# A change to a kernel

A Trainium2 kernel in Tile for eight cores. Each change is traced through the code before it is run; then its result is given, and at the end why.

## The inputs

From the reference program:

~~~python
kernel_name = 'mk_adj_preln_d4_adj_r2_61312c'
~~~

The reference program's inputs, by name, type and shape, before any split over the cores:

~~~text
x: bfloat16 [8, 1024, 256]
adj: bfloat16 [8, 1024, 1024]
nodemask: bfloat16 [8, 1024]
L0_gnn_Wqk: bfloat16 [256, 512]
L0_gnn_Wv: bfloat16 [256, 256]
L1_gnn_Wq: bfloat16 [256, 256]
L1_gnn_bq: bfloat16 [256]
L1_gnn_Wk: bfloat16 [256, 256]
L1_gnn_bk: bfloat16 [256]
L1_gnn_Wv: bfloat16 [256, 256]
L1_gnn_bv: bfloat16 [256]
L1_gnn_Wo: bfloat16 [256, 256]
L1_gnn_bo: bfloat16 [256]
L2_gnn_W1: bfloat16 [512, 256]
L2_gnn_b1: bfloat16 [512]
L2_gnn_gamma: bfloat16 [512]
L2_gnn_beta: bfloat16 [512]
L2_gnn_W2: bfloat16 [256, 512]
L2_gnn_b2: bfloat16 [256]
L3_gnn_Wq_w: bfloat16 [256, 256]
L3_gnn_Wq_b: bfloat16 [256]
L3_gnn_Wk_w: bfloat16 [256, 256]
L3_gnn_Wk_b: bfloat16 [256]
L3_gnn_Wv_w: bfloat16 [256, 256]
L3_gnn_Wv_b: bfloat16 [256]
~~~

## The kernel

This version passes the check below.

~~~python
from concourse import bass, mybir
from concourse.masks import make_identity
from concourse.replica_groups import get_cc_xor_peer_info
BF = mybir.dt.bfloat16
F32 = mybir.dt.float32
ALU = mybir.AluOpType
ACT = mybir.ActivationFunctionType
AX = mybir.AxisListType
ET = mybir.EngineType
N = 1024
D = 256
P = 128
T = N // P
H = 8
HD = D // H
L1_SCALE = 2.0 * HD ** -0.5
NEG = -3.0e38
EPS = 1e-5
LAG = 8
def input_shard_spec():
    b = ("core_a", "core_b", "hbm")
    return {"x": (b, None, None), "adj": (b, None, None), "nodemask": (b, None)}
def kernel(tc, ins, outs):
    nc = tc.nc
    with (
        tc.sbuf_pool(name="const", bufs=1) as cp,
        tc.sbuf_pool(name="work", bufs=3) as wp,
        tc.sbuf_pool(name="att", bufs=4) as ap_,
        tc.psum_pool(name="psS", bufs=2) as psS,
        tc.psum_pool(name="psB", bufs=4) as psB,
        tc.manual_schedule(engines={ET.PE, ET.Activation, ET.DVE, ET.Pool, ET.SP}),
    ):
        build(tc, nc, ins, outs[0], cp, wp, ap_, psS, psB)
PIECES = tuple((t, 1) for t in range(T))
def build(tc, nc, ins, out, cp, wp, ap_, psS, psB):
    x_in, adj_in, mask_in = ins["x"], ins["adj"], ins["nodemask"]
    V, S, G_, PE, SP = nc.vector, nc.scalar, nc.gpsimd, nc.tensor, nc.sync
    def ps_small(shape, dtype=F32):
        return psB.tile(shape, dtype, name="b")
    S.preload_act_table_set("natural_log_exp_and_others")
    xb = cp.tile([P, T, D], BF, name="xb", tag="t_xb_qT")
    xpm = cp.tile([P, T, D], BF, name="xpm", tag="t_xpm_h2")
    adjT = cp.tile([P, T, N], BF, name="adjT")
    adj = cp.tile([P, T, N], BF, name="adj", tag="t_adj_ev")
    wqkT = cp.tile([P, 4, D], BF, name="wqkT", tag="t_wqk_W1")
    w0 = cp.tile([P, 2, 2 * D], BF, name="w0", tag="t_w0_W2")
    adj_rows = adj_in[0].rearrange("(p t) k -> t p k", t=T)
    xb_src = x_in[0].rearrange("(t p) d -> p t d", p=P)
    SP.dma_start(out=xb[:, 0:4, :], in_=xb_src[:, 0:4, :])
    S.dma_start(out=xb[:, 4:8, :], in_=xb_src[:, 4:8, :])
    mrow = cp.tile([T, P], BF, name="mrow")
    S.dma_start(out=mrow[:], in_=mask_in[0].rearrange("(r p) -> r p", p=P))
    S.dma_start(out=w0[:], in_=ins["L0_gnn_Wqk"][:, :].rearrange("(a p) o -> p a o", p=P))
    for t in range(T):
        SP.dma_start_transpose(out=adjT[:, :, t * P:(t + 1) * P], in_=adj_rows[t])
    SP.dma_start(out=xpm[:], in_=x_in[0].rearrange("(p t) d -> p t d", t=T))
    def wT(name, rows, cols, tag=None):
        t = cp.tile([P, cols // P, rows], BF, name=name + "T", tag=tag or name + "T")
        SP.dma_start_transpose(out=t[:], in_=ins[name][:, :])
        return t
    WkT = wT("L1_gnn_Wk", D, D)
    WqT = wT("L1_gnn_Wq", D, D)
    adj_pm = adj_in[0].rearrange("(p t) k -> p t k", t=T)
    SP.dma_start(out=adj[:, 0:2, :], in_=adj_pm[:, 0:2, :])
    WvT = wT("L1_gnn_Wv", D, D)
    SP.dma_start(out=adj[:, 2:8, :], in_=adj_pm[:, 2:8, :])
    WoT = wT("L1_gnn_Wo", D, D)
    V3T = wT("L3_gnn_Wv_w", D, D)
    epsc = cp.tile([P, 1], F32, name="epsc")
    G_.memset(epsc[:], EPS)
    neghalf = cp.tile([P, 1], F32, name="neghalf")
    G_.memset(neghalf[:], -0.5)
    ident = cp.tile([P, P], BF, name="ident")
    make_identity(nc, ident[:])
    mpm = cp.tile([P, T], BF, name="mpm")
    G_.dma_start(out=mpm[:], in_=mask_in[0].rearrange("(p t) -> p t", t=T))
    vec = cp.tile([22, P], BF, name="vec")
    r = 0
    for v, n in [
        (ins["L1_gnn_bq"], 2), (ins["L1_gnn_bk"], 2), (ins["L1_gnn_bv"], 2),
        (ins["L2_gnn_b1"], 4), (ins["L2_gnn_gamma"], 4), (ins["L2_gnn_beta"], 4),
        (ins["L3_gnn_Wq_b"], 2), (ins["L3_gnn_Wk_b"], 2),
    ]:
        src = v[0, :] if len(v.shape) == 2 else v[:]
        G_.dma_start(out=vec[r:r + n, :], in_=src.rearrange("(r p) -> r p", p=P))
        r += n
    mpmf = cp.tile([P, T], F32, name="mpmf")
    G_.tensor_copy(mpmf[:], mpm[:])
    identf = cp.tile([P, P], F32, name="identf")
    make_identity(nc, identf[:])
    ones_mat = cp.tile([P, P], F32, name="ones_mat")
    G_.memset(ones_mat[:], 1.0)
    mean_mat = cp.tile([P, P], BF, name="mean_mat")
    G_.memset(mean_mat[:], 1.0 / 512)
    hmask = cp.tile([P, 4], F32, name="hmask")
    G_.memset(hmask[:], 0.0)
    for j in range(4):
        G_.memset(hmask[32 * j:32 * j + 32, j:j + 1], 1.0)
    def bc_load(name):
        t = cp.tile([P, D], BF, name=name + "_bc")
        G_.dma_start(out=t[:], in_=ins[name][:].partition_broadcast(P))
        return t
    Wq3 = cp.tile([P, 2, D], BF, name="Wq3")
    Wk3 = cp.tile([P, 2, D], BF, name="Wk3")
    NQ = 4
    qTz = cp.tile([P, 4, 2, NQ * P], BF, name="qTz")
    def rstd(dst, var, scale=1.0):
        S.activation(dst, var, ACT.Ln, bias=epsc[:], scale=scale)
        S.activation(dst, dst, ACT.Exp, scale=-0.5)
    def tr_pair(xn, hT, t, slots, eng="s"):
        ps = ps_small([P, 2, 2 * P], BF)
        for k in range(2):
            for a in range(2):
                PE.transpose(ps[:, a, k * P:(k + 1) * P], xn[:, t + k, a * P:(a + 1) * P], ident[:])
        if not slots:
            if eng == "v":
                V.tensor_scalar_max(hT[:, :, t * P:(t + 2) * P], ps[:], 0.0)
            else:
                S.activation(hT[:, :, t * P:(t + 2) * P], ps[:], ACT.Relu)
            return
        for a in range(2):
            o = hT[:, a, :].rearrange("p (q t) -> p t q", t=T)[:, t:t + 2, :]
            i = ps[:, a, :].rearrange("p (t q) -> p t q", t=2)
            if eng == "v":
                V.tensor_copy(o, i)
            else:
                S.copy(o, i)
    def tr_slot(xn, hT, t, n, eng):
        ps = ps_small([P, 2, n * P], BF)
        for k in range(n):
            for a in range(2):
                PE.transpose(ps[:, a, k * P:(k + 1) * P], xn[:, t + k, a * P:(a + 1) * P], ident[:])
        (V.tensor_copy if eng == "v" else S.copy)(hT[:, :, t * P:(t + n) * P], ps[:])
    def tr_pair_split(xn, hT, t):
        for a in range(2):
            ps = ps_small([P, 2, P], BF)
            for k in range(2):
                PE.transpose(ps[:, k, :], xn[:, t + k, a * P:(a + 1) * P], ident[:])
            o = hT[:, a, :].rearrange("p (q t) -> p t q", t=T)[:, t:t + 2, :]
            (V.tensor_copy if a else S.copy)(o, ps[:])
    def warm(n):
        ps = psS.tile([P, N], F32, name="s")
        for _ in range(n):
            PE.matmul(ps[:, 0:512], ident[:], xb[:, 0:2, :], start=True, stop=True)
    def stats_all(ts, src, mv):
        prev = None
        for t in ts:
            st = wp.tile([P, 6], F32, name="bnst", bufs=6)
            V.bn_stats(st[:], src(t))
            if prev is not None:
                V.bn_aggr(mv[:, prev[0], :], prev[1][:])
            prev = (t, st)
        V.bn_aggr(mv[:, prev[0], :], prev[1][:])
    def neg_mean(eng, nm, mv, rs, ts):
        if eng is V:
            V.scalar_tensor_tensor(nm[:, ts], mv[:, ts, 0], -1.0, rs[:, ts], ALU.mult, ALU.mult)
            return
        for t in range(ts.start, ts.stop):
            eng.tensor_scalar(nm[:, t:t + 1], mv[:, t, 0:1], rs[:, t:t + 1], -1.0, ALU.mult, ALU.mult)
    def relu_ln(dst, src, rs, nm, t):
        S.activation(dst, src, ACT.Relu, bias=nm[:, t:t + 1], scale=rs[:, t:t + 1])
    mv0 = cp.tile([P, T, 2], F32, name="mv0")
    rs0 = cp.tile([P, T], F32, name="rs0")
    xn0 = cp.tile([P, T, D], BF, name="xn0", tag="t_xn")
    hm = cp.tile([P, T, D], BF, name="hm", tag="t_hm_z2")
    h0T = cp.tile([P, 2, N], BF, name="h0T", tag="t_hT")
    nm0 = cp.tile([P, T], F32, name="nm0")
    maskT = cp.tile([P, T], F32, name="maskT")
    def hm0(eng, t):
        eng.tensor_scalar(hm[:, t, :], xn0[:, t, :], 0.0, maskT[:, t:t + 1], ALU.max, ALU.mult)
    def agg_mm(ps, t, js, first, last):
        for j in js:
            PE.matmul(
                ps, adjT[:, j, t * P:(t + 1) * P], hm[:, j, :], start=first and j == js[0], stop=last and j == js[-1]
            )
    def xn_v(t):
        V.tensor_scalar(
            xn0[:, t, :], xb[:, t, :], mv0[:, t, 0:1], rs0[:, t:t + 1], ALU.subtract, ALU.mult
        )
    xbt = lambda t: xb[:, t, :]
    stats_all(range(0, 4), xbt, mv0)
    rstd(rs0[:, 0:4], mv0[:, 0:4, 1])
    mps = ps_small([P, T], BF)
    PE.transpose(mps[:], mrow[:], ident[0:T, 0:T])
    wps = [ps_small([P, 2, D], BF) for _ in range(2)]
    for b in range(4):
        for a in range(2):
            PE.transpose(wps[b // 2][:, b % 2, a * P:(a + 1) * P], w0[:, a, b * P:(b + 1) * P], ident[:])
    stats_all(range(4, 6), xbt, mv0)
    neg_mean(V, nm0, mv0, rs0, slice(0, 4))
    V.tensor_copy(maskT[:], mps[:])
    stats_all(range(6, 8), xbt, mv0)
    for b in range(2):
        V.tensor_copy(wqkT[:, 2 * b:2 * b + 2, :], wps[b][:])
    relu_ln(xn0[:, 0, :], xb[:, 0, :], rs0, nm0, 0)
    relu_ln(xn0[:, 1, :], xb[:, 1, :], rs0, nm0, 1)
    rstd(rs0[:, 4:8], mv0[:, 4:8, 1])
    relu_ln(xn0[:, 2, :], xb[:, 2, :], rs0, nm0, 2)
    relu_ln(xn0[:, 3, :], xb[:, 3, :], rs0, nm0, 3)
    hm0(V, 0)
    hm0(V, 1)
    xn_v(4)
    xn_v(5)
    hm0(V, 4)
    hm0(V, 5)
    xn_v(6)
    hm0(V, 2)
    xn_v(7)
    hm0(V, 6)
    hm0(V, 7)
    hm0(V, 3)
    G_.memset(qTz[:], 0.0)
    G_.dma_start(out=w0[:, :, D:2 * D], in_=ins["L0_gnn_Wv"][:, :].rearrange("(a p) o -> p a o", p=P))
    bo_bc, b2_bc, bv3_bc = bc_load("L1_gnn_bo"), bc_load("L2_gnn_b2"), bc_load("L3_gnn_Wv_b")
    for w, n in ((Wq3, "L3_gnn_Wq_w"), (Wk3, "L3_gnn_Wk_w")):
        G_.dma_start(out=w[:], in_=ins[n][:, :].rearrange("(a p) d -> p a d", p=P))
    HT = cp.tile([P, T, N], BF, name="HT", tag="t_HT_wt3")
    HB = cp.tile([P, T, N], BF, name="HB", tag="t_HB_rr")
    x = cp.tile([P, T, D], F32, name="x")
    wl = cp.tile([P, T], F32, name="wl")
    be = cp.tile([P, T], F32, name="be")
    h0T_s = h0T[:].rearrange("p a (q t) -> p a t q", t=T)
    qts = {}
    warm(3)
    agg0 = psS.tile([P, N], F32, name="s")[:, 0:D]
    tr_pair(xn0, h0T, 0, False)
    agg_mm(agg0, 0, (0, 1), True, False)
    tr_pair(xn0, h0T, 2, False)
    agg_mm(agg0, 0, (4, 5), False, False)
    for a in range(2):
        ps = ps_small([P, D])
        for tb in range(2):
            PE.matmul(
                ps[:], wqkT[:, tb, a * P:(a + 1) * P], wqkT[:, 2 + tb, :], start=tb == 0, stop=tb == 1
            )
        S.copy(w0[:, a, 0:D], ps[:])
    tr_pair(xn0, h0T, 4, False)
    agg_mm(agg0, 0, (2, 6, 7, 3), False, True)
    tr_pair(xn0, h0T, 6, False, "v")
    def q_mm(t):
        ps = ps_small([P, D])
        for a in range(2):
            PE.matmul(ps[:], h0T_s[:, a, t, :], w0[:, a, 0:D], start=a == 0, stop=a == 1)
        qts[t] = wp.tile([P, D], F32, name="qt", tag="qt", bufs=3)
        S.activation(qts[t][:], ps[:], ACT.Copy, scale=mpmf[:, t:t + 1])
    v0 = {}
    def hb(eng, *es):
        for e in es:
            if eng is S:
                S.activation(HB[:, e, :], HT[:, e, :], ACT.Copy, scale=be[:, e:e + 1])
            else:
                eng.tensor_scalar(HB[:, e, :], HT[:, e, :], be[:, e:e + 1], 1.0, ALU.mult, ALU.mult)
    def v_mm(*ts):
        for t in ts:
            if t % 4 == 0:
                v0[t // 4] = psS.tile([P, 4, D], F32, name="s")
            for a in range(2):
                PE.matmul(v0[t // 4][:, t % 4, :], h0T_s[:, a, t, :], w0[:, a, D:2 * D], start=a == 0, stop=a == 1)
    def ht(*es):
        for e in es:
            V.tensor_scalar(
                HT[:, e, :], adjT[:, e, :], 0.0, 0.0, ALU.not_equal, ALU.add, accum_out=be[:, e:e + 1]
            )
    def be_inv(e):
        V.tensor_scalar_max(be[:, e:e + 4], be[:, e:e + 4], 1.0)
        V.reciprocal(be[:, e:e + 4], be[:, e:e + 4])
    agg1 = ps_small([P, D])[:]
    agg_mm(agg1, 1, tuple(range(T)), True, True)
    for t in range(3):
        q_mm(t)
    for t in range(T):
        ps = agg0
        if t == 1:
            ps = agg1
        elif t:
            ps = ps_small([P, D])[:] if t % 2 else psS.tile([P, N], F32, name="s")[:, 0:D]
            agg_mm(ps, t, tuple(range(T)), True, True)
        if t == 2:
            vps = ps_small([P, 22], BF)
            PE.transpose(vps[:], vec[:], ident[0:22, 0:22])
            vT = cp.tile([P, 22], F32, name="vT")
            S.copy(vT[:], vps[:])
        if 2 <= t < T - 1:
            q_mm(t + 1)
        if t == 4:
            hb(S, 2)
        junk = wp.tile([P, D], BF, name="junk", bufs=2)
        V.tensor_tensor_reduce(
            out=junk[:], in0=ps, in1=qts[t][:], scale=1.0 / 16, scalar=0.0,
            op0=ALU.mult, op1=ALU.add, accum_out=wl[:, t:t + 1],
        )
        if t == 1:
            ht(0, 1)
        if t == 2:
            ht(2, 3)
            be_inv(0)
            hb(G_, 0, 1, 3)
        if t in (3, 4):
            ht(2 * t - 2)
            ht(2 * t - 1)
    bqT, bkT, bvT = vT[:, 0:2], vT[:, 2:4], vT[:, 4:6]
    b1T, gamT, betT = vT[:, 6:10], vT[:, 10:14], vT[:, 14:18]
    b3qT = vT[:, 18:20]
    b3b = cp.tile([P, 2], BF, name="b3b")
    G_.tensor_copy(b3b[:], b3qT)
    wmx = cp.tile([P, 1], F32, name="wmx")
    V.reduce_max(wmx[:], wl[:], axis=AX.X)
    be_inv(4)
    hb(V, 7)
    hb(S, 6)
    hb(G_, 4, 5)
    v_mm(0, 1, 2, 3)
    psm = ps_small([P, P])
    PE.matmul(psm[:], wmx[:].to_broadcast([P, P]), identf[:], start=True, stop=True)
    v_mm(4, 5, 6, 7)
    ngm = cp.tile([P, 1], F32, name="ngm")
    V.tensor_reduce(ngm[:], psm[:], axis=AX.X, op=ALU.max, negate=True)
    we = cp.tile([P, T], F32, name="we")
    wes = cp.tile([P, 1], F32, name="wes")
    S.activation(we[:], wl[:], ACT.Exp, bias=ngm[:], scale=1.0, accum_out=wes[:])
    psz = ps_small([P, 1])
    PE.matmul(psz[:], ones_mat[:], wes[:], start=True, stop=True)
    sm = cp.tile([P, T], F32, name="sm")
    rz0 = cp.tile([P, 1], F32, name="rz0")
    V.reciprocal(rz0[:], psz[:])
    V.tensor_scalar_mul(sm[:], we[:], rz0[:])
    Gm = cp.tile([P, T, N], BF, name="Gm")
    left = [N - m * P for m in range(T)]
    def g_bank(*parts, ps=None):
        ps = ps_small([P, 512]) if ps is None else ps
        o = 0
        for n, (m, c0, w) in enumerate(parts):
            for e in range(T):
                PE.matmul(
                    ps[:, o:o + w], HT[:, e, m * P:(m + 1) * P], HB[:, e, c0:c0 + w], start=e == 0, stop=e == T - 1
                )
                if e < T - 1 or n < len(parts) - 1:
                    yield w / 2048
            o += w
        o = 0
        for m, c0, w in parts:
            S.copy(Gm[:, m, c0:c0 + w], ps[:, o:o + w])
            o += w
            left[m] -= w
            if left[m] == 0 and m < T - 1:
                SP.dma_start_transpose(out=Gm[:, m + 1:T, m * P:(m + 1) * P], in_=Gm[:, m, (m + 1) * P:N])
        yield w / 2048
    hn1 = cp.tile([P, T, D], BF, name="hn1", tag="t_xn")
    h1T = cp.tile([P, 2, N], BF, name="h1T", tag="t_hT")
    mv1 = cp.tile([P, T, 2], F32, name="mv1")
    rs1 = cp.tile([P, T], F32, name="rs1")
    nm1 = cp.tile([P, T], F32, name="nm1")
    kT = cp.tile([P, 2, N], BF, name="kT", tag="t_kT")
    qT = cp.tile([P, 2, N], BF, name="qT", tag="t_xb_qT")
    def nat(dst, m, half):
        return dst[:, m, :].rearrange("p (q t) -> p t q", t=T)[:, 4 * half:4 * half + 4, :]
    def proj(W, hT, m, half):
        ps = ps_small([P, 512])
        for a in range(2):
            PE.matmul(
                ps[:].rearrange("p (t q) -> p t q", t=4), W[:, a, m * P:(m + 1) * P], nat(hT, a, half),
                start=a == 0, stop=a == 1,
            )
        return ps
    def k_proj(W, bias, dst, hT, m, half, eng):
        ps = proj(W, hT, m, half)[:].rearrange("p (t q) -> p t q", t=4)
        if eng == "v":
            V.tensor_scalar_add(nat(dst, m, half), ps, bias[:, m:m + 1])
        else:
            S.activation(nat(dst, m, half), ps, ACT.Identity, bias=bias[:, m:m + 1])
    def q_proj(W, bias, dst, hT, m, half, eng):
        ps = proj(W, hT, m, half)
        o = dst[:, m, half * 512:(half + 1) * 512]
        if eng == "v":
            V.tensor_scalar_add(o, ps[:], bias[:, m:m + 1])
        else:
            S.activation(o, ps[:], ACT.Identity, bias=bias[:, m:m + 1])
    def q_strips(j, t, n):
        js = slice(32 * j, 32 * j + 32)
        b = (t % NQ) * P
        G_.dma_start(out=qTz[js, j, :, b:b + n * P], in_=qT[js, :, t * P:(t + n) * P])
    def q_mask(h):
        G_.tensor_scalar(
            qTz[:, h % 4, h // 4, 0:P], qT[:, h // 4, 0:P], hmask[:, h % 4:h % 4 + 1], 1.0, ALU.mult, ALU.mult
        )
    sts = {}
    def s_mm(u):
        t, h = u // H, u % H
        sts[u] = psS.tile([P, N], F32, name="s")
        for half in range(2):
            hs = slice(half * 512, (half + 1) * 512)
            PE.matmul(sts[u][:, hs], qTz[:, h % 4, h // 4, (t % NQ) * P:(t % NQ + 1) * P], kT[:, h // 4, hs], start=True, stop=True)
    bst = {}
    def ln1_add(*ts):
        for k in ts:
            V.scalar_tensor_tensor(
                x[:, k, :], v0[k // 4][:, k % 4, :], sm[:, k:k + 1], xpm[:, k, :], ALU.mult, ALU.add
            )
    def ln1_add_pool(k):
        S.activation(x[:, k, :], v0[k // 4][:, k % 4, :], ACT.Copy, scale=sm[:, k:k + 1])
        G_.tensor_add(x[:, k, :], x[:, k, :], xpm[:, k, :])
    def ln1_hv(*ks):
        for k in ks:
            V.tensor_scalar(hn1[:, k, :], x[:, k, :], mv1[:, k, 0:1], rs1[:, k:k + 1], ALU.subtract, ALU.mult)
        for k in ks:
            V.tensor_scalar_max(hn1[:, k, :], hn1[:, k, :], 0.0)
    def ln1_bn(t):
        for k in (t, t + 1):
            bst[k] = wp.tile([P, 6], F32, name="bnst", bufs=6)
            V.bn_stats(bst[k][:], x[:, k, :])
    def ln1_ag(t):
        for k in (t, t + 1):
            V.bn_aggr(mv1[:, k, :], bst[k][:])
        rstd(rs1[:, t:t + 2], mv1[:, t:t + 2, 1])
    def ln1_h(t):
        neg_mean(G_, nm1, mv1, rs1, slice(t, t + 2))
        for k in (t, t + 1):
            relu_ln(hn1[:, k, :], x[:, k, :], rs1, nm1, k)
    dnc = cp.tile([P, T], F32, name="dnc")
    dnr = cp.tile([P, N], F32, name="dnr")
    dn_ps = []
    def dn_part(t):
        if t == 0:
            dn_ps.append(ps_small([P, T]))
        for e in range(T):
            PE.matmul(
                dn_ps[0][:, t:t + 1], HT[:, e, t * P:(t + 1) * P], adjT[:, e, 0:1], start=e == 0, stop=e == T - 1
            )
    dnw = cp.tile([P, 2, T], F32, name="dnw")
    def dn_col():
        V.tensor_single_scalar(dnw[:, 1, :], dnw[:, 0, :], 0.0, ALU.is_gt)
        V.tensor_scalar_max(dnc[:], dnw[:, 0, :], 1e-37)
        V.reciprocal(dnc[:], dnc[:])
        G_.tensor_mul(dnc[:], dnc[:], dnw[:, 1, :])
    def dn_row(half):
        ps = ps_small([P, 512])
        for k in range(4):
            t = half * 4 + k
            PE.matmul(
                ps[:, k * P:(k + 1) * P], dnc[:, t:t + 1].to_broadcast([P, P]), identf[:], start=True, stop=True
            )
            if k == 3:
                S.copy(dnr[:, half * 512:(half + 1) * 512], ps[:])
            yield 0.26
    M3 = cp.tile([P, 2, D], BF, name="M3")
    b3T = cp.tile([P, 2], F32, name="b3T")
    c1 = cp.tile([P, D], F32, name="c1")
    bvb = cp.tile([P, 2, P], BF, name="bvb")
    G_.tensor_copy(bvb[:], bvT.unsqueeze(2).to_broadcast([P, 2, P]))
    def fold_mm(ps):
        for m in range(2):
            for o in range(2):
                PE.matmul(
                    ps[:, 512 + m * D:512 + (m + 1) * D], Wq3[:, o, m * P:(m + 1) * P], Wk3[:, o, :],
                    start=o == 0, stop=o == 1,
                )
        for a in range(2):
            PE.matmul(ps[:, 0:D], bvb[:, a, :], WoT[:, a, :], start=a == 0, stop=a == 1)
        for m in range(2):
            for o in range(2):
                PE.matmul(
                    ps[:, D + m:D + m + 1], Wk3[:, o, m * P:(m + 1) * P], b3b[:, o:o + 1], start=o == 0, stop=o == 1
                )
    def fold_copy(ps):
        S.copy(c1[:], ps[:, 0:D])
        S.copy(b3T[:], ps[:, D:D + 2])
        S.copy(M3[:], ps[:, 512:1024].rearrange("p (m d) -> p m d", m=2))
    def c1_jobs():
        pool_jobs.append(lambda: G_.tensor_add(c1[:], c1[:], bo_bc[:]))
        for t in range(T):
            pool_jobs.append(lambda t=t: G_.tensor_add(x[:, t, :], x[:, t, :], c1[:]))
    def q_late(m):
        q_proj(WqT, bqT, qT, h1T, m, 1, "s")
        yield 0.5
    for t in range(4, T):
        ln1_add_pool(t)
    g0 = g_bank((0, 0, 512))
    for _ in g0:
        pass
    for t in range(T):
        dn_part(t)
    ln1_add(0, 1)
    ln1_bn(0)
    ln1_add(2)
    ln1_ag(0)
    ln1_add(3)
    ln1_bn(2)
    ln1_h(0)
    ln1_ag(2)
    ln1_bn(4)
    S.copy(dnw[:, 0, :], dn_ps[0][:])
    neg_mean(G_, nm1, mv1, rs1, slice(2, 4))
    ln1_ag(4)
    relu_ln(hn1[:, 2, :], x[:, 2, :], rs1, nm1, 2)
    ln1_bn(6)
    v1 = cp.tile([P, T, H, HD + 1], BF, name="v1", tag="t_v")
    G_.memset(v1[:, :, :, HD:HD + 1], 1.0)
    W2c = cp.tile([P, 4, D + 1], BF, name="W2c")
    gb = cp.tile([P, 2, 4, P], BF, name="gb", tag="t_hm_z2")
    gamb, betb = gb[:, 0], gb[:, 1]
    G_.tensor_copy(betb, betT.unsqueeze(2).to_broadcast([P, 4, P]))
    G_.tensor_scalar_mul(gamb, gamT.unsqueeze(2).to_broadcast([P, 4, P]), 1.0 / 512)
    G_.memset(W2c[:, :, D:D + 1], 1.0 / 512)
    def v_proj(kt2, eng):
        ps = ps_small([P, 2, D])
        for k in range(2):
            for a in range(2):
                PE.matmul(
                    ps[:, k, :], h1T[:, a, (2 * kt2 + k) * P:(2 * kt2 + k + 1) * P], WvT[:, a, :], start=a == 0, stop=a == 1
                )
        o, i = v1[:, 2 * kt2:2 * kt2 + 2, :, 0:HD], ps[:].rearrange("p k (h d) -> p k h d", h=H)
        if eng == "v":
            at(now[0] + 1, V.tensor_copy, o, i)
        else:
            S.copy(o, i)
    ln1_ag(6)
    relu_ln(hn1[:, 3, :], x[:, 3, :], rs1, nm1, 3)
    ln1_hv(4, 5)
    ln1_hv(6, 7)
    tr_pair(hn1, h1T, 0, True, "v")
    fold = psS.tile([P, N], F32, name="s")
    fold_mm(fold)
    warm(2)
    tr_pair(hn1, h1T, 2, True)
    warm(1)
    tr_pair(hn1, h1T, 4, True)
    warm(1)
    tr_pair_split(hn1, h1T, 6)
    k_proj(WkT, bkT, kT, h1T, 0, 0, "s")
    k_proj(WkT, bkT, kT, h1T, 0, 1, "s")
    fold_copy(fold)
    ps = proj(WqT, h1T, 0, 0)
    for h in range(4):
        V.tensor_scalar(
            qTz[:, h, 0, 0:P], ps[:, 0:P], bqT[:, 0:1], hmask[:, h:h + 1], ALU.add, ALU.mult
        )
    S.activation(qT[:, 0, 0:512], ps[:], ACT.Identity, bias=bqT[:, 0:1])
    s_mm(0)
    s_mm(1)
    dn_col()
    q_proj(WqT, bqT, qT, h1T, 1, 0, "s")
    k_proj(WkT, bkT, kT, h1T, 1, 0, "s")
    W1T = wT("L2_gnn_W1", 2 * D, D, "t_wqk_W1")
    W2T = wT("L2_gnn_W2", D, 2 * D, "t_w0_W2")
    wt = cp.tile([P, 2, D], F32, name="wt")
    w2g = {}
    def w2_col(hb_, step):
        if step == 0:
            w2g[hb_] = wp.tile([P, D], F32, name="w2g", tag="qt", bufs=3)
            G_.tensor_scalar_mul(w2g[hb_][:], W2T[:, hb_, :], gamT[:, hb_:hb_ + 1])
        else:
            G_.tensor_sub(W2c[:, hb_, 0:D], w2g[hb_][:], wt[:, 0, :])
    def w2_fold():
        ps = ps_small([P, 2, D])
        for k, l in ((0, gamb), (1, betb)):
            for hb_ in range(4):
                PE.matmul(ps[:, k, :], l[:, hb_, :], W2T[:, hb_, :], start=hb_ == 0, stop=hb_ == 3)
            if k:
                S.copy(wt[:], ps[:])
                for hb_ in range(4):
                    slow_jobs.insert(2 * hb_, lambda hb_=hb_: w2_col(hb_, 0))
                    slow_jobs.insert(2 * hb_ + 1, lambda hb_=hb_: w2_col(hb_, 1))
            yield 0.52
    h2 = cp.tile([P, T, D], BF, name="h2", tag="t_xpm_h2")
    mv2 = cp.tile([P, T, 2], F32, name="mv2")
    rs2 = cp.tile([P, T, 2], F32, name="rs2")
    pts, ptTs, pvs, pbank, tmp = {}, {}, {}, {}, {}
    def unit(u):
        t = u // H
        prod = ap_.tile([P, N], F32, name="prod")
        mx = wp.tile([P, 2], F32, name="mx", bufs=6)
        V.tensor_tensor_reduce(
            out=prod[:], in0=sts[u][:], in1=adj[:, t, :], scale=L1_SCALE, scalar=NEG,
            op0=ALU.mult, op1=ALU.max, accum_out=mx[:, 0:1],
        )
        G_.tensor_scalar(mx[:, 1:2], mx[:, 0:1], -1.0, 1.0, ALU.mult, ALU.mult)
        if u % 2 == 0:
            pts[u // 2] = ap_.tile([P, 2, N], BF, name="pt", bufs=3)
        pt = pts[u // 2]
        S.activation(pt[:, u % 2, :], prod[:], ACT.Exp, bias=mx[:, 1:2], scale=1.0)
        if u % 2 and u < NU - 1:
            ptT = ap_.tile([P, 16, P], BF, name="ptT", bufs=4)
            ptTs[u // 2] = ptT
            SP.dma_start_transpose(out=ptT[:], in_=pt[:].rearrange("p a k -> p (a k)"))
    def pv_unit(u):
        t, h = u // H, u % H
        if h == 0:
            pbank[t] = ps_small([P, 512])
            pvs[t] = pbank[t][:, 0:H * (HD + 1)].rearrange("p (h d) -> p h d", h=H)
        ptT = ptTs[u // 2]
        for kb in range(T):
            PE.matmul(
                pvs[t][:, h], ptT[:, (u % 2) * T + kb, :], v1[:, kb, h, :], start=kb == 0, stop=kb == T - 1
            )
    def late(t):
        return t >= T - 3
    def fin_r(t):
        rz = wp.tile([P, H], F32, name="rz")
        V.reciprocal(rz[:], pvs[t][:, :, HD])
        tmp[t] = rz
    def fin_a(t):
        if t >= T - 2:
            fin_r(t)
        rz = tmp[t]
        ctx = wp.tile([P, D], BF, name="ctx")
        V.tensor_tensor(
            ctx[:].rearrange("p (h d) -> p h d", h=H), pvs[t][:, :, 0:HD],
            rz[:].unsqueeze(2).to_broadcast([P, H, HD]), op=ALU.mult,
        )
        tmp[t] = ctx
    def fin_b(t):
        ctx = tmp[t]
        cps = pbank[t][:, 384:512].bitcast(BF).rearrange("p (a q) -> p a q", a=2)
        for a in range(2):
            PE.transpose(cps[:, a, :], ctx[:, a * P:(a + 1) * P], ident[:])
        ctxT = wp.tile([P, 2, P], BF, name="ctxT")
        S.copy(ctxT[:], cps)
        tmp[t] = ctxT
    def fin_c(t):
        ctxT = tmp[t]
        ops = pbank[t][:, 0:D]
        for a in range(2):
            PE.matmul(ops, ctxT[:, a, :], WoT[:, a, :], start=a == 0, stop=a == 1)
        tmp[t] = ops
    def fin_c2(t):
        V.tensor_tensor(x[:, t, :], tmp[t], x[:, t, :], op=ALU.add)
    def fin_d(t):
        st = wp.tile([P, 6], F32, name="bnst", bufs=6)
        V.bn_stats(st[:], x[:, t, :])
        tmp[t] = st
    def fin_e(t):
        V.bn_aggr(mv2[:, t, :], tmp[t][:])
        r0 = rs2[:, t, 0:1]
        if late(t):
            rstd(r0, mv2[:, t, 1:2])
        else:
            pool_jobs.append(lambda: pool_rstd(t))
            for k in range(2):
                pool_jobs.append(lambda k=k: pool_h2(t, k))
            slow_jobs.append(lambda: fin_g(t))
            slow_jobs.append(lambda: fin_h(t))
    def pool_rstd(t):
        r0 = rs2[:, t, 0:1]
        G_.tensor_scalar(r0, mv2[:, t, 1:2], 1.0, EPS, ALU.mult, ALU.add)
        G_.tensor_tensor(r0, r0, neghalf[:], op=ALU.pow)
        G_.tensor_scalar(rs2[:, t, 1:2], mv2[:, t, 0:1], -1.0, 1.0, ALU.mult, ALU.mult)
    def pool_h2(t, step):
        if step == 0:
            G_.tensor_scalar(h2[:, t, :], x[:, t, :], rs2[:, t, 1:2], rs2[:, t, 0:1], ALU.add, ALU.mult)
        else:
            G_.tensor_scalar_max(h2[:, t, :], h2[:, t, :], 0.0)
    def fin_f1(t):
        tmp[t] = wp.tile([P, D], F32, name="xc", tag="qt", bufs=3)
        V.tensor_scalar(tmp[t][:], x[:, t, :], mv2[:, t, 0:1], 0.0, ALU.subtract, ALU.max)
    def fin_f2(t):
        V.tensor_scalar_mul(h2[:, t, :], tmp[t][:], rs2[:, t, 0:1])
    def fin_g(t):
        G_.tensor_add(x[:, t, :], x[:, t, :], h2[:, t, :])
    def fin_h(t):
        G_.tensor_add(x[:, t, :], x[:, t, :], b2_bc[:])
    NU = T * H
    jobs = {}
    pool_jobs, slow_jobs = [], []
    def at(u, fn, *args):
        jobs.setdefault(u, []).append((fn, args))
    fills = [g_bank((0, 512, 512)), g_bank((1, 128, 512))]
    fills += [g_bank((1, 640, 384), (3, 896, 128)), q_late(0), q_late(1), dn_row(0), g_bank((2, 256, 512)), dn_row(1)]
    fills += [g_bank((2, 768, 256), (6, 768, 256)), w2_fold(), g_bank((3, 384, 512)), g_bank((4, 512, 512))]
    fills += [g_bank((5, 640, 384), (7, 896, 128))]
    def q_strip_job(*args):
        pool_jobs.append(lambda: q_strips(*args))
    ended = [-9, -9]
    cur = []
    credit = [0.0]
    def fill(u, budget):
        credit[0] = min(credit[0] + budget, max(budget, 0.5))
        while credit[0] > 0:
            if not cur:
                if not fills or u < ended[-2] + 4:
                    return
                cur.append(fills.pop(0))
            c = next(cur[0], None)
            if c is None:
                ended.append(u)
                cur.clear()
            else:
                credit[0] -= c
    now = [0]
    at(0, k_proj, WkT, bkT, kT, h1T, 1, 1, "s")
    for h, u in ((4, 1), (5, 1), (6, 2), (7, 3)):
        at(u, q_mask, h)
    for n in range(4):
        at(n + 3, v_proj, n, "vsss"[n])
    for j in range(4):
        at(3, q_strip_job, j, 1, 1)
        at(7, q_strip_job, j, 2, 2)
        at(24, q_strip_job, j, 4, 2)
        at(33, q_strip_job, j, 6, 2)
    at(8, c1_jobs)
    room = [0.38] * (NU + 16)
    for t in range(T - 1):
        last = t * H + 7 + LAG
        for fn, d, r in (
            (fin_r, 1, 0.1), (fin_a, 2, 0.3), (fin_b, 3, -0.13), (fin_c, 5, -0.26), (fin_c2, 6, 0.3), (fin_d, 7, 0.3), (fin_e, 8, 0)
        ):
            if last + d < NU:
                at(last + d, fn, t)
                room[last + d] += r
    for u in range(5, NU):
        jobs.setdefault(u, []).insert(0, (fill, (u, room[u])))
    oP = {}
    pieces = [(0, hf, j) for j in range(5) for hf in range(2)]
    pieces += [(1, hf, j) for j in range(5) for hf in range(2)]
    pieces += [(dd, hf, j) for j in range(5, T) for hf in range(2) for dd in range(2)]
    def conv1(n):
        for _ in range(n):
            dd, hf, j = pieces.pop(0)
            if dd == 0 and j == 0:
                oP[0, hf] = ps_small([P, 512])[:]
            if (dd, hf, j) == (1, 0, 0):
                st = psS.tile([P, N], F32, name="s")
                for k in range(2):
                    oP[1, k] = st[:, k * 512:(k + 1) * 512]
            PE.matmul(
                oP[dd, hf], h2[:, j, dd * P:(dd + 1) * P], Gm[:, j, hf * 512:(hf + 1) * 512],
                start=j == 0, stop=j == T - 1,
            )
    for u in range(NU):
        now[0] = u
        unit(u)
        if 1 <= u < NU - 1:
            s_mm(u + 1)
        if u >= LAG:
            pv_unit(u - LAG)
        done = 0
        while done < len(jobs.get(u, [])):
            fn, args = jobs[u][done]
            fn(*args)
            done += 1
        if u < NU - 1 and (pool_jobs or slow_jobs):
            (pool_jobs or slow_jobs).pop(0)()
        if u >= 54 and not fills and not cur and u % 2 == 0:
            conv1(2)
    assert not fills and not cur and not pool_jobs
    wt3 = cp.tile([P, T, N], BF, name="wt3", tag="t_HT_wt3")
    for j in range(T):
        SP.dma_start(
            out=wt3[16 * j:16 * j + 16, :, :], in_=adjT[:, j, :]
        )
    ptL = ap_.tile([P, 16, P], BF, name="ptT", bufs=4)
    ptTs[NU // 2 - 1] = ptL
    tr = psS.tile([P, 2, T, P], BF, name="s")
    def pe_tr(u):
        k = u % 2
        for kb in range(T):
            PE.transpose(tr[:, k, kb, :], pts[u // 2][:, k, kb * P:(kb + 1) * P], ident[:])
        V.tensor_copy(ptL[:, 8 * k:8 * k + 8, :], tr[:, k])
    a, b, c = T - 3, T - 2, T - 1
    fin_a(b)
    pe_tr(NU - 2)
    conv1(len(pieces) - 20)
    fin_b(b)
    pv_unit(NU - 8)
    pv_unit(NU - 7)
    conv1(1)
    pe_tr(NU - 1)
    fin_c(b)
    fin_c2(b)
    pv_unit(NU - 6)
    pv_unit(NU - 5)
    conv1(1)
    pv_unit(NU - 4)
    pv_unit(NU - 3)
    pv_unit(NU - 2)
    pv_unit(NU - 1)
    fin_a(c)
    conv1(2)
    fin_b(c)
    fin_d(b)
    fin_f1(a)
    fin_e(b)
    fin_f2(a)
    conv1(2)
    fin_c(c)
    fin_c2(c)
    fin_f1(b)
    fin_d(c)
    fin_f2(b)
    fin_e(c)
    fin_f1(c)
    fin_f2(c)
    conv1(len(pieces))
    for job in slow_jobs:
        job()
    for t in (a, b):
        fin_g(t)
        fin_h(t)
    oT = cp.tile([P, 2, N], BF, name="oT", tag="t_xb_qT")
    rr = cp.tile([P, 8, N], BF, name="rr", tag="t_HB_rr")
    z2 = cp.tile([P, T, D], BF, name="z2", tag="t_hm_z2")
    sv = cp.tile([P, T, 2], F32, name="sv")
    sr = cp.tile([P, T], F32, name="sr")
    for half in range(2):
        hs = slice(half * 512, (half + 1) * 512)
        for dd in range(2):
            V.tensor_mul(oT[:, dd, hs], oP[dd, half], dnr[:, hs])
    def w1_mm(m, half):
        hs = slice(half * 512, (half + 1) * 512)
        ps = ps_small([P, 512])
        for a in range(2):
            PE.matmul(ps[:], W1T[:, a, m * P:(m + 1) * P], oT[:, a, hs], start=a == 0, stop=a == 1)
        if m == 2 and half == 0:
            V.tensor_scalar(rr[:, m, hs], ps[:], b1T[:, m:m + 1], 0.0, ALU.add, ALU.max)
        else:
            S.activation(rr[:, m, hs], ps[:], ACT.Relu, bias=b1T[:, m:m + 1])
        (G_ if m == 0 else V).tensor_mul(rr[:, 4 + m, hs], rr[:, m, hs], rr[:, m, hs])
    def z_pair(t, ps):
        for k in range(2):
            ts_ = slice((t + k) * P, (t + k + 1) * P)
            for hb_ in range(4):
                PE.matmul(ps[k][:, 0:D + 1], rr[:, hb_, ts_], W2c[:, hb_, :], start=hb_ == 0, stop=hb_ == 3)
        for k in range(2):
            ts_ = slice((t + k) * P, (t + k + 1) * P)
            for n, hb_ in enumerate((1, 2, 3, 0)):
                PE.matmul(
                    ps[k][:, D + 1:D + 2], rr[:, 4 + hb_, ts_], mean_mat[:, 0:1], start=n == 0, stop=n == 3
                )
        for k in range(2):
            V.tensor_copy(sv[:, t + k, :], ps[k][:, D:D + 2])
    def z_var(t):
        nv = wp.tile([P, 2], F32, name="nv")
        V.tensor_mul(nv[:], sv[:, t:t + 2, 0], sv[:, t:t + 2, 0])
        for k in range(2):
            V.tensor_scalar(sv[:, t + k, 1:2], sv[:, t + k, 1:2], nv[:, k:k + 1], 0.0, ALU.subtract, ALU.max)
        rstd(sr[:, t:t + 2], sv[:, t:t + 2, 1])
    def z_norm(t, ps):
        for k in range(2):
            V.scalar_tensor_tensor(
                z2[:, t + k, :], ps[k][:, 0:D], sr[:, t + k:t + k + 1], wt[:, 1, :], ALU.mult, ALU.add
            )
    def warm_b(n):
        ps = psS.tile([P, N], F32, name="s")
        for _ in range(n):
            PE.matmul(ps[:, 0:512], ident[:], Gm[:, 0, 0:512], start=True, stop=True)
    for m in range(4):
        w1_mm(m, 0)
    for m in range(4):
        w1_mm(m, 1)
    fin_g(c)
    fin_h(c)
    zps = {}
    for g in range(4):
        if g >= 2:
            zps[g] = [ps_small([P, D + 2])[:] for _ in range(2)]
        else:
            st = psS.tile([P, 2, 512], F32, name="s")
            zps[g] = [st[:, k, :] for k in range(2)]
        z_pair(2 * g, zps[g])
        z_var(2 * g)
        if g:
            z_norm(2 * g - 2, zps[g - 1])
    z_norm(6, zps[3])
    warm_b(4)
    hn3 = cp.tile([P, T, D], BF, name="hn3", tag="t_xn")
    h3T = cp.tile([P, 2, N], BF, name="h3T", tag="t_hT")
    mv3 = cp.tile([P, T, 2], F32, name="mv3")
    rs3 = cp.tile([P, T], F32, name="rs3")
    nm3 = cp.tile([P, T], F32, name="nm3")
    st3 = {}
    def conv2(t):
        ps = ps_small([P, D])
        for j in range(T):
            PE.matmul(ps[:], Gm[:, j, t * P:(t + 1) * P], z2[:, j, :], start=j == 0, stop=j == T - 1)
        V.scalar_tensor_tensor(x[:, t, :], ps[:], dnc[:, t:t + 1], x[:, t, :], ALU.mult, ALU.add)
        st3[t] = wp.tile([P, 6], F32, name="bnst", bufs=6)
        V.bn_stats(st3[t][:], x[:, t, :])
    def ln3_pair(t):
        for k in (t, t + 1):
            V.bn_aggr(mv3[:, k, :], st3[k][:])
        rstd(rs3[:, t:t + 2], mv3[:, t:t + 2, 1])
        neg_mean(G_, nm3, mv3, rs3, slice(t, t + 2))
        for k in (t, t + 1):
            relu_ln(hn3[:, k, :], x[:, k, :], rs3, nm3, k)
    q3 = cp.tile([P, 2, N], BF, name="q3", tag="t_xb_qT")
    v3 = cp.tile([P, T, D + 1], BF, name="v3", tag="t_v")
    G_.memset(v3[:, :, D:D + 1], 1.0)
    def ln3_a(t):
        V.bn_aggr(mv3[:, t, :], st3[t][:])
        rstd(rs3[:, t:t + 1], mv3[:, t, 1:2])
        st3[t] = wp.tile([P, D], F32, name="xc", tag="qt", bufs=3)
        V.tensor_scalar(st3[t][:], x[:, t, :], mv3[:, t, 0:1], 0.0, ALU.subtract, ALU.max)
    def ln3_b(t):
        V.tensor_scalar_mul(hn3[:, t, :], st3[t][:], rs3[:, t:t + 1])
    def q3_proj(m, half):
        ps = ps_small([P, 512])
        cs = slice(half * 512, (half + 1) * 512)
        for a in range(2):
            PE.matmul(ps[:], M3[:, a, m * P:(m + 1) * P], h3T[:, a, cs], start=a == 0, stop=a == 1)
        S.activation(q3[:, m, cs], ps[:], ACT.Identity, bias=b3T[:, m:m + 1])
    for t in range(T):
        conv2(t)
        if t in (1, 3, 5):
            ln3_pair(t - 1)
        if t in (4, 6):
            tr_slot(hn3, h3T, t - 4, 2, "s")
        if t == 6:
            ln3_a(6)
    ln3_b(6)
    tr_slot(hn3, h3T, 4, 2, "s")
    q3_proj(0, 0)
    ln3_a(7)
    q3_proj(1, 0)
    ln3_b(7)
    def scores3(q, g):
        qs = slice(q * 256, (q + 1) * 256)
        ks = slice(g * 4, g * 4 + 4)
        st = psS.tile([P, 4, 256], F32, name="s")
        for kk in range(4):
            kt = g * 4 + kk
            for a in range(2):
                PE.matmul(st[:, kk, :], h3T[:, a, kt * P:(kt + 1) * P], q3[:, a, qs], start=a == 0, stop=a == 1)
        ex = wp.tile([P, 4, 256], BF, name="ex", tag="ex", bufs=2)
        S.activation(ex[:], st[:], ACT.Exp)
        V.tensor_mul(wt3[:, ks, qs], ex[:], wt3[:, ks, qs])
    def v3_proj(k2, eng):
        ps = ps_small([P, 2, D])
        for k in range(2):
            kt = 2 * k2 + k
            for a in range(2):
                PE.matmul(ps[:, k, :], h3T[:, a, kt * P:(kt + 1) * P], V3T[:, a, :], start=a == 0, stop=a == 1)
        (V.tensor_copy if eng == "v" else S.copy)(v3[:, 2 * k2:2 * k2 + 2, 0:D], ps[:])
    v3_proj(0, "v")
    v3_proj(1, "s")
    tr_slot(hn3, h3T, 6, 1, "v")
    scores3(0, 0)
    tr_slot(hn3, h3T, 7, 1, "v")
    scores3(1, 0)
    v3_proj(2, "s")
    for t in range(T):
        G_.tensor_add(x[:, t, :], x[:, t, :], bv3_bc[:])
    evA = cp.tile([P, 8, 4, D], BF, name="evA", tag="t_HB_rr")
    evB = cp.tile([P, 8, 4, D], BF, name="evB", tag="t_adj_ev")
    ev = []
    for t0, n in PIECES:
        e = (evB if t0 >= 4 else evA)[:].rearrange("p r t d -> p (r t d)")
        o = t0 % 4 * 8 * D
        ev.append(e[:, o:o + 8 * n * D].rearrange("p (r f) -> p r f", r=8))
    oq = cp.tile([P, T * D], BF, name="oq", tag="t_xpm_h2")
    out_v = out[:, :, :].rearrange("b (p t) d -> p b t d", t=T)
    with tc.collective(replica_groups=[list(range(8))], shared_outs=[evA[:], evB[:]], sems=9) as cc:
        def pv3(t):
            ps = ps_small([P, D + 1])
            for kt in range(T):
                PE.matmul(ps[:], wt3[:, kt, t * P:(t + 1) * P], v3[:, kt, :], start=kt == 0, stop=kt == T - 1)
            rz = wp.tile([P, 1], F32, name="rz3")
            V.reciprocal(rz[:], ps[:, D:D + 1])
            V.scalar_tensor_tensor(
                oq[:, t * D:(t + 1) * D], ps[:, 0:D], rz[:], x[:, t, :], ALU.mult, ALU.add
            )
            for q, (t0, n) in enumerate(PIECES):
                if t == t0 + n - 1:
                    send(q)
        def send(q):
            t0, n = PIECES[q]
            mine = oq[:, t0 * D:(t0 + n) * D]
            if q >= 6:
                own(S, q)
            for arm in tc.SwitchCoreId([ET.Pool], n=128):
                r = arm.logical % 8
                if r == 0:
                    if q == 0:
                        cc.wait_entry_barrier(synchronizes=[ev[q]])
                else:
                    to = get_cc_xor_peer_info(arm.logical, r)
                    cc.remote_dma(
                        ev[q][:, r, :], mine, remote_sem=cc.sems[q], pid=to.peer_pid,
                        routing_id=to.peer_routing_id, dma_engine_mask=to.peer_dma_mask, local_sem=cc.sems[8],
                    )
        def own(eng, q):
            t0, n = PIECES[q]
            mine = oq[:, t0 * D:(t0 + n) * D]
            eng.dma_start(out=out_v[:, 0, t0:t0 + n, :], in_=mine.rearrange("p (t d) -> p t d", t=n))
        def store(q):
            t0, n = PIECES[q]
            if q < 6:
                own(SP, q)
            for arm in tc.SwitchCoreId([ET.Pool, ET.SP], n=128):
                if arm.logical % 8 == 0:
                    inc = sum(
                        bin(get_cc_xor_peer_info(arm.logical + r, r).peer_dma_mask).count("1") for r in range(1, 8)
                    )
                    cc.wait_inc(cc.sems[q], inc, acquire=[ev[q]])
                    for bs in (slice(1, 4), slice(4, 8)):
                        SP.dma_start(
                            out=out_v[:, bs, t0:t0 + n, :],
                            in_=ev[q][:, bs, :].rearrange("p b (t d) -> p b t d", t=n),
                        )
        scores3(0, 1)
        v3_proj(3, "v")
        scores3(1, 1)
        q3_proj(0, 1)
        pv3(0)
        q3_proj(1, 1)
        pv3(1)
        scores3(2, 0)
        pv3(2)
        store(0)
        scores3(2, 1)
        pv3(3)
        store(1)
        scores3(3, 0)
        pv3(4)
        store(2)
        scores3(3, 1)
        pv3(5)
        store(3)
        pv3(6)
        pv3(7)
        for q in range(4, 8):
            store(q)
        for arm in tc.SwitchCoreId([ET.Pool], n=128):
            r = arm.logical % 8
            if r:
                mask = get_cc_xor_peer_info(arm.logical, r).peer_dma_mask
                cc.wait_inc(
                    cc.sems[8], len(PIECES) * bin(mask).count("1"), acquire_for_writing=[oq[:]], block_collective=True
                )
~~~

## The check

Each version is built for the chip and then run in the instruction-level simulator with its race detector on. The run must end, and the outputs must be finite and agree with the reference within bounds. A version can fail by a data race, a semaphore race, a deadlock, NaN or inf, wrong values, a read of memory that it has not written, or a refusal by the build. The simulator fills memory that was never written with NaN and refuses most reads of bytes that still belong to an earlier tile. Tile gives a tile its slot at its first write; tiles of one tag take their slots in the order in which the code first writes them, while other ready work may be reordered; a deadlock over slots is found when the kernel is built. The race detector takes semaphore waits and drains, with what follows from them, as order. Queue order serves between TensorE's matmuls and transposes, except in the row-tile case below; on another engine it does not order a compute instruction's write after an earlier compute instruction's read, whatever the distance. It also counts as data races, when nothing orders them, two engines on one PSUM bank and 32-partition quadrant, reads included; two matmuls from different row tiles of one tiling mode into one bank and quadrant; and two Pool instructions in which different Q7 cores both read or both write the same 16 partitions, the cores being counted from each operand's start partition. A wait on an engine's compute instruction covers its earlier compute instructions. Most reads of SBUF or PSUM bytes last written under another tensor's name are refused, padding included.

## Change 1, to the kernel above

~~~diff
--- before.py
+++ after.py
@@ -624,6 +624,10 @@
         tmp[t] = ops
     def fin_c2(t):
         V.tensor_tensor(x[:, t, :], tmp[t], x[:, t, :], op=ALU.add)
+    def fin_o(t):
+        o = wp.tile([P, D], F32, name="xc", tag="qt", bufs=3)
+        S.copy(o[:], tmp[t])
+        pool_jobs.insert(0, lambda: G_.tensor_add(x[:, t, :], x[:, t, :], o[:]))
     def fin_d(t):
         st = wp.tile([P, 6], F32, name="bnst", bufs=6)
         V.bn_stats(st[:], x[:, t, :])
@@ -701,7 +705,10 @@
     for t in range(T - 1):
         last = t * H + 7 + LAG
         for fn, d, r in (
-            (fin_r, 1, 0.1), (fin_a, 2, 0.3), (fin_b, 3, -0.13), (fin_c, 5, -0.26), (fin_c2, 6, 0.3), (fin_d, 7, 0.3), (fin_e, 8, 0)
+            (fin_r, 1, 0.1), (fin_a, 2, 0.3), (fin_b, 3, -0.13), (fin_c, 5, -0.26), *(
+                ((fin_c2, 6, 0.3), (fin_d, 7, 0.3), (fin_e, 8, 0)) if late(t) else
+                ((fin_o, 6, 0), (fin_d, 8, 0.3), (fin_e, 9, 0))
+            ),
         ):
             if last + d < NU:
                 at(last + d, fn, t)
~~~

### Trace

1. Hunks.
   - Hunk 1 adds `fin_o(t)`. It takes an F32 `[P, D]` tile of tag "qt" (3 slots), has ACT copy `tmp[t]` out of `pbank[t]`, and puts a Pool add into `x[:, t, :]` at the head of `pool_jobs`.
   - Hunk 2 uses it for t = 0..4 in place of `fin_c2`, drops the 0.3 in `room[last+6]`, and moves `fin_d` and `fin_e` to last+8 and last+9. `late(t)` is true from t = 5, so t = 5 keeps the old list.

2. Operands. `S.copy(o[:], tmp[t])` reads F32 PSUM columns 0:256 and writes SBUF; ACT may do both. The add has SBUF operands only, so the Trainium skill's ban on GpSimd touching PSUM is respected. Shapes are all [128, 256]. `o` is local to each call, so the lambda keeps its own tile. Legal.

3. Does the add come before the statistics? For t = 0, last = 15: `fin_o` at u = 21, and the end of that unit runs `(pool_jobs or slow_jobs).pop(0)()`, which takes index 0, the add. `fin_d` is at 23. For t = 2 the units are 37 and 39; for t = 4 they are 53 and 55. All adds lie below NU-1 = 63. `fin_d` overwrites `tmp[0]` only after the copy has been emitted. Tile orders ACT to Pool to DVE by semaphores, and `manual_schedule` shows no hand-written wait here. Closed.

4. Is x already past its c1 addition? Strips take pops 3..10; c1 takes 11; `x[:, 0..7] += c1` takes 12..19. The first new add is at 21. These are ordered Pool updates over identical partitions.

5. Do displaced strips arrive late? Jobs at 24 pop at 24..27, needed by `s_mm(32)`, emitted at u = 31. At u = 33 two `pool_h2` jobs stand first, so strips take 35, 36, 38, 39 with the add at 37; needed at u = 47. In time.

6. Budget: does `q_late` still precede the strips at 24? G1 ends at 10 (6 × 0.38 = 2.28), G2 at 15. Cumulative room is 6.09 at u = 20, so G3 ends there and `q_late(0)` is emitted, credit -0.41. Then u = 21 gives -0.03 and u = 22 gives 0.35, ending it. `u < ended[-2] + 4` holds the next until 20 + 4 = 24. At 24 credit is 0.5, and `fill` sits at index 0 of the unit's jobs, so `q_late(1)` is emitted before the strips. It closes with no spare unit.

7. Do the fills finish before `assert not fills and not cur and not pool_jobs`? Continuing: dn_row(0) 26–29, G4 29–33, dn_row(1) 33–35, G5 37–40, w2_fold 40–43, G6 44–48, G7 48–53, G8 53–57. All end by 57. The last `pool_jobs` come from `fin_e(4)` at 56 and pop at 56..58. The assert holds.

8. Effect on conv1. It now runs at 58, 60, 62: six pieces, leaving 26. `conv1(len(pieces) - 20)` issues six, up to `(1, 1, 0)`, so later calls meet the same pieces. Node block 4 of `h2` is written at 57 and 58, before j = 4 is read.

9. PSUM slots. Could delayed G8 make four psB slots run out? At 56: pbank[5], pbank[6], G8. At 58 G8's copy is already emitted; pbank[5], pbank[6], oP[0,0] and oP[0,1] make four. pbank[7] follows `fin_c2(5)` at 61. Strict rotation would put oP[0,0] behind pbank[5], but slots come from a free pool. pbank[4] is released after the copy at 53, the same unit as before.

10. "qt" slots. `qts` tiles are long read. w2 jobs begin at 43; pairs fall at 43/44, 46/47, 51/52, 54/55, so no w2g waits across a `fin_o`. At most two tiles are held in any case, and each reader is queued soon after its writer. In the tail `xc` tiles peak below three. No cycle.

11. Slow jobs. Fewer free pops leave `fin_g`/`fin_h` for t = 2..4 to `for job in slow_jobs: job()`, still before `conv2` reads x and after `h2` is ready. W2c is complete by 55.

12. PSUM collisions and values. ACT replaces DVE as reader of the tracked tile pbank[t]; no other tile shares that bank. The sum is the same in F32.

13. Weighing: no fault was found. The riskiest effect is the reduced fill budget, closed by `fill` coming first at u = 24 and by G8 ending at 57. The riskiest access is the Pool add on x, closed by `pool_jobs.insert(0, ...)` popping in the same unit. The forecast is a pass.

Verdict before the run: it passes the check (chance of passing: 88 in 100).

### Result

The version passed the check.

## Why change 1 passed

A near version read memory that it had not written, or went out of bounds:

~~~text
concourse.bass_interp.WorkerFailure: Worker process crashed during simulation: 1 (exit code 1), 2 (exit code 1), 3 (exit code 1), 4 (exit code 1), 5 (exit code 1), 6 (exit code 1), 7 (exit code 1), 8 (exit code 1)
Worker 1 raised RuntimeError: Attempt to read data for sbuf tensor mv2_738 (id: 108) accessed memory that's uninitialized
(The other workers' errors are in this exception's `raised`, and on stderr.)
~~~

From that version to this one:

~~~diff
--- before.py
+++ after.py
@@ -706,5 +706,8 @@
         last = t * H + 7 + LAG
         for fn, d, r in (
-            (fin_r, 1, 0.1), (fin_a, 2, 0.3), (fin_b, 3, -0.13), (fin_c, 5, -0.26), (fin_o, 6, 0), (fin_d, 8, 0.3), (fin_e, 9, 0)
+            (fin_r, 1, 0.1), (fin_a, 2, 0.3), (fin_b, 3, -0.13), (fin_c, 5, -0.26), *(
+                ((fin_c2, 6, 0.3), (fin_d, 7, 0.3), (fin_e, 8, 0)) if late(t) else
+                ((fin_o, 6, 0), (fin_d, 8, 0.3), (fin_e, 9, 0))
+            ),
         ):
             if last + d < NU:
~~~

The change could most easily have broken at t = 5, the last node block whose `fin_` stages run inside the unit loop. There `last = t * H + 7 + LAG` is 5·8 + 7 + 8 = 55, NU is 64, and `if last + d < NU` silently drops any stage that falls at 64 or later.

The near version gave every t the longer list. For t = 5, `fin_o` landed at 61 and `fin_d` at 63, but `fin_e` at 55 + 9 = 64 was dropped. The tail calls `fin_e(b)` and `fin_e(c)` for t = 6 and 7 only, so nothing wrote `mv2[:, 5, :]`. It also calls `fin_f1(a)` with a = 5, whose `V.tensor_scalar` takes `mv2[:, t, 0:1]`. The message, an uninitialized read of `mv2_738`, fits this; it names no index, but block 5 is the only block of `mv2` left without a writer, since `fin_e` for t = 0..4 falls at 56 or earlier and the tail writes 6 and 7.

Here `if late(t)` keeps the old offsets for t = 5: `fin_c2` at 61, `fin_d` at 62, `fin_e` at 63, all below 64. For t = 4 the longest stage is at 47 + 9 = 56. For t = 6, `last` is 63, so every stage is dropped in both versions and the tail supplies them. The deciding rule comes from the code: a cut stage needs another writer. Reading never-written memory is what the message reports.

On a chip. No chip run of this version is shown, and a pass in the simulator leaves that open.

The trace in hindsight. The forecast was right. The fill, pool and conv1 counts recompute: `q_late(1)` is emitted at 24, G8 ends at 57, six pieces are issued in the loop, and the jobs for t = 2..4 remain for the tail.

The decisive place was only brushed. Step 1 notes "t = 5 keeps the old list" and step 9 puts `fin_c2(5)` at 61, but no step sets last + 9 = 64 against `if last + d < NU`, or asks who writes `mv2[:, 5, :]` before `fin_f1(a)`. Step 13 names the fill budget and the Pool add as the riskiest instead.

Step 9's free-pool slot argument rests on the builder's allocator; the pass shows that no slot deadlock arose.

To carry over. When a change delays stages in a schedule that drops those past a limit, compute the last iteration's offsets against that limit, and check that whatever is dropped still has a writer before the tail reads it.
